# A change to a kernel

A Trainium2 kernel in raw Bass. Each change is traced through the code before it is run; then its result is given, and at the end why.

## The inputs

The reference program's inputs, by name, type and shape:

~~~text
x: float32 [4, 256, 256]
cond_2048: float32 [4, 256]
L0_cond_rms_weight: float32 [256]
L0_cond_Wk: float32 [256, 256]
L0_cond_Wo: float32 [256, 256]
L0_cond_ln_gamma: float32 [256]
L0_cond_ln_beta: float32 [256]
L0_ffn_Wr: float32 [256, 8]
L0_ffn_We: float32 [8, 256, 256]
L0_ffn_be: float32 [8, 256]
~~~

## The kernel

This version passes the check below. Lines that stand in the diff are not repeated here, as marked.

~~~python
from contextlib import ExitStack
import concourse.bass as bass
from concourse import mybir
# ... lines 4 to 13 stand in the diff
    cond: bass.AP,
    rms_weight: bass.AP,
    Wk: bass.AP,
    Wo: bass.AP,
    ln_gamma: bass.AP,
    ln_beta: bass.AP,
    Wr: bass.AP,
    We: bass.AP,
    be: bass.AP,
    out: bass.AP,
):
    B, S, H = x.shape
    E, _, F = We.shape
    N_BLOCKS = 8
    LAYER = 1
    EPS = 1e-6
    T = B * S // P
    C = H // P
    NB = B * N_BLOCKS
    PB = P // NB
    BP = P // B
# ... lines 35 to 40 stand in the diff
    out_v = out.rearrange("b s h -> (b s) h").rearrange("(p t) h -> p t h", t=T)
    halves = "(c p) -> c p"
    ctx = ExitStack()
    with ctx:
        def sb(name, shape, dt=F32):
            return ctx.enter_context(nc.sbuf_tensor(name, shape, dt))
        def sem(name):
            return ctx.enter_context(nc.semaphore(name))
        x_sb = sb("x_sb", [P, T, H])
        x1 = sb("x1", [P, T, H])
        out_sb = sb("out_sb", [P, T, F])
        wk_sb = sb("wk_sb", [P, C, H])
        wo_sb = sb("wo_sb", [P, C, H])
        wkT = sb("wkT", [P, C, H])
        woT = sb("woT", [P, C, H])
        vec_rows = sb("vec_rows", [4 * C, P])
        vec = sb("vec", [P, 4 * C])
        kq = sb("kq", [P, C])
        u_sb = sb("u_sb", [P, C])
        x_pair = sb("x_pair", [P, 2, 2, H])
        x_sum = sb("x_sum", [P, H])
        blkT = sb("blkT", [P, C, NB])
        to_sum = sb("to_sum", [P, C, 2, NB])
        proj_sb = sb("proj_sb", [P, H])
        k_ln = sb("k_ln", [P, NB])
        k_rstd = sb("k_rstd", [P, NB])
        score = sb("score", [P, NB])
        score_max = sb("score_max", [P, B])
        score_c = sb("score_c", [P, NB])
        prob = sb("prob", [P, NB])
        prob_sum = sb("prob_sum", [P, B])
        prob_rec = sb("prob_rec", [P, B])
        weighted = sb("weighted", [P, C, NB])
        attended = sb("attended", [P, C, B])
        att_bc = sb("att_bc", [P, C, P])
        ident = sb("ident", [P, P])
        ones = sb("ones", [P, P])
        blk_sel = sb("blk_sel", [P, NB])
        iota_e = sb("iota_e", [P, E])
        eps = sb("eps", [P, 1])
        stats = sb("stats", [P, T, 6])
        mv = sb("mv", [P, T, 2])
        v_ln = sb("v_ln", [P, T])
        y0 = sb("y0", [P, T])
        y_a = sb("y_a", [P, T])
        y_b = sb("y_b", [P, T])
        y_c = sb("y_c", [P, T])
        rstd = sb("rstd", [P, T])
        z = sb("z", [P, 2, H])
        h32 = sb("h32", [P, 2, C, P])
        h_hi = sb("h_hi", [P, 2, C, P], F32R)
        h_lo = sb("h_lo", [P, 2, C, P], F32R)
        we_sb = sb("we_sb", [P, E, C, F])
# ... lines 94 to 103 stand in the diff
        is_2nd = sb("is_2nd", [P, 2, E])
        e_2nd = sb("e_2nd", [P, 2, 1])
        e_den = sb("e_den", [P, 2, 1])
        e_rec = sb("e_rec", [P, 2, 1])
        e_both = sb("e_both", [P, 2, E])
        gates = sb("gates", [P, 2, E])
        gates_3 = sb("gates_3", [P, 2, 3 * Q])
        gatesT = sb("gatesT", [3 * Q, 2, P], F32R)
        acc = sb("acc", [P, 2, F])
        stage = sb("stage", [P, 2, 5, F])
        part = sb("part", [P, 2, 4, F])
# ... lines 115 to 123 stand in the diff
        vecT_ready, vec_ready = sem("vecT_ready"), sem("vec_ready")
        wkT_raw, wkT_ready = sem("wkT_raw"), sem("wkT_ready")
        woT_raw, woT_ready = sem("woT_raw"), sem("woT_ready")
        kq_ready, u_raw, u_ready = sem("kq_ready"), sem("u_raw"), sem("u_ready")
        x_sum_ready, blk_raw, blk_ready = sem("x_sum_ready"), sem("blk_raw"), sem("blk_ready")
        keys_ready, key_sq_ready, ub_ready, key_sums_ready = (
# ... lines 130 to 139 stand in the diff
            sem("logits_ready"), sem("top_ready"), sem("e_ready"), sem("gates_ready"))
        parts_ready = sem("parts_ready")
        gatesT_raw, gatesT_ready = sem("gatesT_raw"), sem("gatesT_ready")
# ... lines 143 to 149 stand in the diff
        @block.sync
# ... lines 151 to 166 stand in the diff
            nc.gpsimd.iota(iota_e[:], pattern=[[1, E]], base=0, channel_multiplier=0,
                           allow_small_or_imprecise_dtypes=True)
            pool.wait_ge(pool_done, 1)
            nc.gpsimd.affine_select(out=ident[:], in_=ones[:], compare_op=ALU.is_equal, fill=0.0, base=0,
                                    pattern=[[-1, P]], channel_multiplier=1)
            nc.gpsimd.affine_select(out=blk_sel[:], in_=ones[:, 0:NB], compare_op=ALU.is_ge, fill=0.0, base=0,
                                    pattern=[[-PB, NB]], channel_multiplier=1).then_inc(pool_done, 1)
# ... lines 174 to 186 stand in the diff
            for t in range(2, T):
                nc.gpsimd.tensor_add(x1[:, t], x_sb[:, t], proj_sb[:]).then_inc(x1_ready, 1)
            SUMS = 4
            def sum_up(t, s, done):
                pool.wait_ge(bank_free[1], t + 1)
                nc.gpsimd.tensor_add(part[:, s, 0], stage[:, s, 0], stage[:, s, 1]).then_inc(pool_done, 1)
                pool.wait_ge(bank_free[2], t + 1)
                pool.wait_ge(pool_done, done + 1)
                nc.gpsimd.tensor_add(part[:, s, 1], acc[:, s], part[:, s, 0]).then_inc(pool_done, 1)
                pool.wait_ge(bias_staged, t + 1)
                pool.wait_ge(pool_done, done + 2)
                nc.gpsimd.tensor_add(part[:, s, 2], stage[:, s, 2], part[:, s, 1]).then_inc(pool_done, 1)
                pool.wait_ge(bank_free[3], t + 1)
                pool.wait_ge(pool_done, done + 3)
# ... lines 201 to 213 stand in the diff
                nc.scalar.copy(we_hi[:, e], we_sb[:, e]).then_inc(we_hi_ready, 1)
            act.wait_ge(wkT_raw, 1)
# ... lines 216 to 232 stand in the diff
                nc.scalar.activation(v_ln[:, t0:t1], mv[:, t0:t1, 1], ACT.Ln, bias=eps[:]).then_inc(act_done, 1)
                act.wait_ge(act_done, k + 1)
                nc.scalar.activation(y0[:, t0:t1], v_ln[:, t0:t1], ACT.Exp, scale=-0.5).then_inc(y0_ready, 1)
            def scale_shift(u, s):
                act.wait_ge(zT_ready, u + 1)
                if not isinstance(u, int) or u >= 2:
                    act.wait_ge(lo_ready, u - 1)
                for c in range(C):
                    last = nc.scalar.activation(h32[:, s, c], ps_zT[:, c * P:(c + 1) * P], ACT.Identity,
                                                bias=vec[:, C + c:C + c + 1], scale=vec[:, c:c + 1])
                last.then_inc(h_ready, 1)
            def second_gate(u, s):
                act.wait_ge(top_ready, u + 1)
                nc.scalar.activation(e_2nd[:, s], top_v[:, s, 0:1], ACT.Exp, bias=top_v[:, s, 1:2],
                                     scale=-1.0).then_inc(e_ready, 1)
            def copy_gatesT(t, s):
                act.wait_ge(gatesT_raw, t + 1)
                nc.scalar.activation(gatesT[:, s], ps_small[0:3 * Q, GATES_T], ACT.Identity).then_inc(gatesT_ready, 1)
            def gated(t, s, n, k):
                act.wait_ge(bank_ready[n], t + 1)
                for j in range(EB):
                    e = EB * n + j
                    last = nc.scalar.activation(stage[:, s, k + j], ring[n][:, j * F:(j + 1) * F], ACT.Copy,
                                                scale=gates[:, s, e:e + 1])
                last.then_inc(bank_free[n], 1)
            def stage_bias(t, s):
                act.wait_ge(bias_ready, t + 1)
                nc.scalar.activation(stage[:, s, 2], ps_bias[:, 0:F], ACT.Identity).then_inc(bias_staged, 1)
            act.wait_ge(x1_0_ready, 1)
            nc.scalar.activation(proj_sb[:], ps_proj[:, 0:H], ACT.Identity).then_inc(proj_copied, 1)
            rstd_start(1, 0, 1)
            act.wait_ge(vec_ready, 1)
            act.wait_ge(zT_ready, 1)
# ... lines 266 to 273 stand in the diff
                if isinstance(t, int) and t == 0:
                    second_gate(0, 0)
                copy_gatesT(t, s)
                if not isinstance(t, int) or t >= 2:
# ... lines 278 to 288 stand in the diff
                step(2 * i, 0, False)
                step(2 * i + 1, 1, False)
            step(T - 2, 0, False)
# ... lines 292 to 302 stand in the diff
            dve.wait_ge(vecT_ready, 1)
            nc.vector.tensor_copy(vec[:], bank[2][:, 0:4 * C]).then_inc(vec_ready, 1)
            dve.wait_ge(vec_ready, 1)
            nc.vector.tensor_tensor(kq[:], vec[:, 2 * C:3 * C], vec[:, 3 * C:4 * C], ALU.mult).then_inc(kq_ready, 1)
            dve.wait_ge(x_in[2], 16)
            link(nc.vector.tensor_add(x_pair[:, 1], x_pair[:, 0], x_sb[:, 4:6]))
            dve.wait_ge(x_in[3], 16)
            link(nc.vector.tensor_add(x_pair[:, 0], x_pair[:, 1], x_sb[:, 6:8]))
            nc.vector.tensor_add(x_sum[:], x_pair[:, 0, 0], x_pair[:, 0, 1]).then_inc(x_sum_ready, 1)
            dve.wait_ge(u_raw, 1)
            nc.vector.tensor_copy(u_sb[:], bank[3][:, 0:C]).then_inc(u_ready, 1)
            dve.wait_ge(u_ready, 1)
            dve.wait_ge(blk_raw, 1)
            nc.vector.tensor_copy(blkT[:].rearrange("p c n -> p (c n)"), bank[4][:, 0:C * NB]).then_inc(blk_ready, 1)
            dve.wait_ge(blk_ready, 1)
            for c in range(C):
                last = nc.vector.tensor_scalar(to_sum[:, c, 1], blkT[:, c], u_sb[:, c:c + 1], None, ALU.mult)
# ... lines 320 to 329 stand in the diff
            link(nc.vector.tensor_reduce(score_max[:], score[:].rearrange(by_seq, b=B), AX_X, ALU.max))
            nc.vector.tensor_tensor(score_c[:].rearrange(by_seq, b=B), score[:].rearrange(by_seq, b=B),
# ... lines 332 to 344 stand in the diff
                                    prob_rec[:].unsqueeze(1).unsqueeze(3).to_broadcast([P, C, B, BP]),
                                    ALU.mult).then_inc(att_ready, 1)
            def token_stats(tiles):
                for t in tiles:
                    last = nc.vector.bn_stats(stats[:, t], x1[:, t])
                link(last)
                for t in tiles:
                    last = nc.vector.bn_aggr(mv[:, t], stats[:, t])
                last.then_inc(var_ready, 1)
            def refine(k, t0, t1):
                ts = slice(t0, t1)
                dve.wait_ge(var_ready, k)
                dve.wait_ge(y0_ready, k)
                link(nc.vector.tensor_tensor(y_a[:, ts], y0[:, ts], y0[:, ts], ALU.mult))
                link(nc.vector.scalar_tensor_tensor(out=y_b[:, ts], in0=mv[:, ts, 1], scalar=EPS, in1=y_a[:, ts],
                                                    op0=ALU.add, op1=ALU.mult))
                link(nc.vector.tensor_scalar(y_c[:, ts], y_b[:, ts], -0.5, 1.5, ALU.mult, ALU.add))
                link(nc.vector.tensor_tensor(rstd[:, ts], y0[:, ts], y_c[:, ts], ALU.mult))
            def normalise(u, s):
                if not isinstance(u, int) or u >= 2:
                    dve.wait_ge(zT_ready, u - 1)
                nc.vector.tensor_scalar(z[:, s], x1[:, u], mv[:, u, 0:1], rstd[:, bass.ds(u, 1)],
                                        ALU.subtract, ALU.mult).then_inc(z_ready, 1)
            def split(u, s):
                dve.wait_ge(h_ready, u + 1)
                if isinstance(u, int) and u == 0:
                    dve.wait_ge(h0_ready, 1)
                if not isinstance(u, int) or u >= 2:
                    dve.wait_ge(bank_ready[BANKS - 1], u - 1)
# ... lines 374 to 420 stand in the diff
            token_stats([0])
            dve.wait_ge(proj_copied, 1)
            link(nc.vector.tensor_add(x1[:, 1], x_sb[:, 1], proj_sb[:]))
            refine(1, 0, 1)
            normalise(0, 0)
            token_stats([1])
            dve.wait_ge(zT_ready, 1)
            nc.vector.tensor_scalar(h32[:, 0, 1], bank[5][:, 0:P], vec[:, 1:2], vec[:, C + 1:C + 2], ALU.mult,
                                    ALU.add).then_inc(h0_ready, 1)
# ... lines 430 to 467 stand in the diff
                for c in range(C):
                    for k in range(C):
# ... lines 470 to 479 stand in the diff
            pe.wait_ge(kq_ready, 1)
            for c in range(C):
                for k in range(C):
                    last = nc.tensor.matmul(bank[3][:, c:c + 1], wk_sb[:, k, c * P:(c + 1) * P], kq[:, k:k + 1],
                                            start=(k == 0), stop=(k == C - 1))
            last.then_inc(u_raw, 1)
            pe.wait_ge(x_sum_ready, 1)
            for c in range(C):
                last = nc.tensor.matmul(bank[4][:, c * NB:(c + 1) * NB], x_sum[:, c * P:(c + 1) * P], blk_sel[:],
                                        start=True, stop=True)
            last.then_inc(blk_raw, 1)
            pe.wait_ge(blk_ready, 1)
            pe.wait_ge(wkT_ready, 1)
            for k in range(C):
                for c in range(C):
                    last = nc.tensor.matmul(bank[5][:, k * NB:(k + 1) * NB], wkT[:, c, k * P:(k + 1) * P], blkT[:, c],
                                            start=(c == 0), stop=(c == C - 1))
            last.then_inc(keys_ready, 1)
            pe.wait_ge(ub_ready, 1)
            pe.wait_ge(key_sq_ready, 1)
            for c in range(C):
# ... lines 501 to 506 stand in the diff
                last = nc.tensor.matmul(ps_proj[:, 0:H], att_bc[:, c], woT[:, c], start=(c == 0), stop=(c == C - 1))
            last.then_inc(proj_ready, 1)
            def transpose_tile(u, s):
                pe.wait_ge(z_ready, u + 1)
                for c in range(C):
                    dst = bank[5][:, 0:P] if c and isinstance(u, int) and u == 0 else ps_zT[:, c * P:(c + 1) * P]
# ... lines 513 to 527 stand in the diff
                nc.tensor.transpose(ps_small[0:3 * Q, GATES_T], gates_3[:, s], ident[:]).then_inc(gatesT_raw, 1)
            def bias(t, s):
                pe.wait_ge(gatesT_ready, t + 1)
                if not isinstance(t, int) or t >= 1:
                    pe.wait_ge(bias_staged, t)
                else:
                    pe.wait_ge(be_ready, 1)
                nc.tensor.matmul(ps_bias[:, 0:F], gatesT[:, s], be_3[:], start=True, stop=True).then_inc(bias_ready, 1)
            def experts(t, s, n, between=()):
# ... lines 537 to 543 stand in the diff
                                           start=(k == 0), stop=(k == TERMS - 1))
                    if k == TERMS - 1:
                        ins.then_inc(bank_ready[n], 1)
                    for at, issue in between:
# ... lines 548 to 563 stand in the diff
            with pe.Fori(1, PAIRS - 1) as i:
                step(2 * i, 0, False)
                step(2 * i + 1, 1, False)
            step(T - 2, 0, False)
            step(T - 1, 1, True)
_INS = ['x', 'cond_2048', 'L0_cond_rms_weight', 'L0_cond_Wk', 'L0_cond_Wo', 'L0_cond_ln_gamma', 'L0_cond_ln_beta',
        'L0_ffn_Wr', 'L0_ffn_We', 'L0_ffn_be']
_OUTS = [((4, 256, 256), 'float32')]
def kernel(**inputs):
    import numpy as _np
    import concourse.bacc as _bacc
    from concourse import mybir as _mybir
    from concourse.bass_utils import run_bass_kernel_spmd as _run
    nc = _bacc.Bacc("TRN2", target_bir_lowering=False, num_devices=1)
    arrays, args = {}, []
    for name in _INS:
        a = _np.ascontiguousarray(inputs[name])
        arrays[f"in_{name}_dram"] = a
        args.append(nc.dram_tensor(f"in_{name}_dram", a.shape, _mybir.dt.from_np(a.dtype), kind="ExternalInput").ap())
    for i, (shape, dtype) in enumerate(_OUTS):
        dt = _mybir.dt.from_np(_np.dtype(dtype))
        args.append(nc.dram_tensor(f"out_{i}_dram", shape, dt, kind="ExternalOutput").ap())
    adaln_ffn_kernel(nc, *args)
    r = _run(nc, [arrays], core_ids=[0])
    got = tuple(r.results[0][f"out_{i}_dram"] for i in range(len(_OUTS)))
    return got[0]
~~~

## The check

Each version is built for the chip and then run in the instruction-level simulator with its race detector on. The run must end, and the outputs must be finite and agree with the reference within bounds. A version can fail by a data race, a semaphore race, a deadlock, NaN or inf, wrong values, a read of memory that it has not written, or a refusal by the build. The simulator fills memory that was never written with NaN and refuses most reads of bytes that still belong to an earlier tile. The race detector takes semaphore waits and drains, with what follows from them, as order. Queue order serves between TensorE's matmuls and transposes, except in the row-tile case below; on another engine it does not order a compute instruction's write after an earlier compute instruction's read, whatever the distance. It also counts as data races, when nothing orders them, two engines on one PSUM bank and 32-partition quadrant, reads included; two matmuls from different row tiles of one tiling mode into one bank and quadrant; and two Pool instructions in which different Q7 cores both read or both write the same 16 partitions, the cores being counted from each operand's start partition. A wait on an engine's compute instruction covers its earlier compute instructions. Most reads of SBUF or PSUM bytes last written under another tensor's name are refused, padding included.

## Change 1, to the kernel above

~~~diff
--- before.py
+++ after.py
@@ -4,10 +4,20 @@
 P = 128
 F32 = mybir.dt.float32
 F32R = mybir.dt.float32r
+BF16 = mybir.dt.bfloat16
 U32 = mybir.dt.uint32
 ALU = mybir.AluOpType
 ACT = mybir.ActivationFunctionType
 AX_X = mybir.AxisListType.X
+class Counted:
+    def __init__(self, engine, semaphore):
+        self.engine, self.semaphore, self.value = engine, semaphore, 0
+    def mark(self, instruction):
+        instruction.then_inc(self.semaphore, 1)
+        self.value = self.value + 1
+        return self.value
+    def link(self, instruction):
+        self.engine.wait_ge(self.semaphore, self.mark(instruction))
 def adaln_ffn_kernel(
     nc: bass.Bass,
     x: bass.AP,
@@ -35,6 +45,8 @@
     BANKS = E * F // 512
     EB = E // BANKS
     PAIRS = T // 2
+    LO_DVE = (0, 4)
+    WARM = (6, 10, 6)
     Q = 32
     assert C == 2 and F == 256 and BANKS == 4 and EB == 2 and T == 8
     x_v = x.rearrange("b s h -> (b s) h").rearrange("(p t) h -> p t h", t=T)
@@ -94,10 +106,11 @@
         we_hi = sb("we_hi", [P, E, C, F], F32R)
         we_lo = sb("we_lo", [P, E, C, F], F32R)
         wr_sb = sb("wr_sb", [P, C, E])
-        wr_hi = sb("wr_hi", [P, C, E], F32R)
-        wr_lo = sb("wr_lo", [P, C, E], F32R)
+        wr_2 = sb("wr_2", [P, C, 2, E], F32R)
         be_sb = sb("be_sb", [3 * Q, F])
         be_3 = sb("be_3", [3 * Q, F], F32R)
+        logits = sb("logits", [P, 2, E])
+        warm = sb("warm", [P, 512], BF16)
         top_v = sb("top_v", [P, 2, 8])
         top_i = sb("top_i", [P, 2, 8], U32)
         is_1st = sb("is_1st", [P, 2, E])
@@ -115,9 +128,11 @@
         bank = [ctx.enter_context(nc.psum_tensor(f"bank{n}", [P, 512], F32)) for n in range(8)]
         ring = bank[0:BANKS]
         ps_zT, ps_bias, ps_small, ps_proj = bank[4], bank[5], bank[6], bank[7]
-        LOGITS, GATES_T = slice(0, E), slice(P, 2 * P)
+        LOGITS, GATES_T = slice(0, 2 * E), slice(P, 2 * P)
         x_in = [sem(f"x_in{i}") for i in range(PAIRS)]
-        wk_in, wo_in, vec_in, wr_in, be_in = sem("wk_in"), sem("wo_in"), sem("vec_in"), sem("wr_in"), sem("be_in")
+        wk_in, wo_in, vec_in, wr_in, be_in = (sem("wk_in"), sem("wo_in"), sem("vec_in"), sem("wr_in"),
+                                             sem("be_in"))
+        affine_in = sem("affine_in")
         we_in = [sem(f"we_in{e}") for e in range(E)]
         const_ready = sem("const_ready")
         pool_done, dve_done, act_done = sem("pool_done"), sem("dve_done"), sem("act_done")
@@ -130,10 +145,12 @@
             sem("keys_ready"), sem("key_sq_ready"), sem("ub_ready"), sem("key_sums_ready"))
         x1_0_ready, proj_copied, x1_ready = sem("x1_0_ready"), sem("proj_copied"), sem("x1_ready")
         h0_ready, zeros_ready, be_ready = sem("h0_ready"), sem("zeros_ready"), sem("be_ready")
+        warm_ready, logits_summed = sem("warm_ready"), sem("logits_summed")
         k_rstd_ready, score_ready, prob_ready = sem("k_rstd_ready"), sem("score_ready"), sem("prob_ready")
         att_ready, proj_ready = sem("att_ready"), sem("proj_ready")
         var_ready, y0_ready = sem("var_ready"), sem("y0_ready")
-        wr_ready, we_hi_ready, we_lo_ready = sem("wr_ready"), sem("we_hi_ready"), sem("we_lo_ready")
+        wr_ready, we_hi_ready, we_lo_ready, we_lo_dve = (
+            sem("wr_ready"), sem("we_hi_ready"), sem("we_lo_ready"), sem("we_lo_dve"))
         z_ready, zT_ready, h_ready = sem("z_ready"), sem("zT_ready"), sem("h_ready")
         hi_ready, lo_ready = sem("hi_ready"), sem("lo_ready")
         logits_ready, top_ready, e_ready, gates_ready = (
@@ -143,7 +160,12 @@
         bias_ready, bias_staged = sem("bias_ready"), sem("bias_staged")
         bank_ready = [sem(f"bank_ready{n}") for n in range(BANKS)]
         bank_free = [sem(f"bank_free{n}") for n in range(BANKS)]
+        part_ready, last_ready = sem("part_ready"), sem("last_ready")
         out_ready, stored = sem("out_ready"), sem("stored")
+        def expert_ps(t, e):
+            if isinstance(t, int) and t == T - 1 and e == E - 1:
+                return ring[0], 0
+            return ring[e // EB], e % EB * F
         block = ctx.enter_context(nc.Block())
         def half(vector, row):
             return vec_rows[C * row:C * (row + 1), :], vector.rearrange(halves, p=P)
@@ -151,16 +173,20 @@
         def _(sp):
             for i in range(PAIRS):
                 sp.dma_start(x_sb[:, 2 * i:2 * i + 2, :], x_v[:, 2 * i:2 * i + 2, :]).then_inc(x_in[i], 16)
-            for n in range(BANKS):
-                for e in range(EB * n, EB * (n + 1)):
-                    sp.dma_start(we_sb[:, e], We[e].rearrange("(c p) f -> p c f", p=P)).then_inc(we_in[e], 16)
-            with sp.Fori(0, PAIRS) as i:
+            sp.dma_start(wo_sb[:], Wo.rearrange("(c p) h -> p c h", p=P)).then_inc(wo_in, 16)
+            for e in range(E):
+                sp.dma_start(we_sb[:, e], We[e].rearrange("(c p) f -> p c f", p=P)).then_inc(we_in[e], 16)
+            with sp.Fori(0, PAIRS - 1) as i:
                 sp.wait_ge(out_ready, 2 * i + 2)
                 sp.dma_start(out_v[:, bass.ds(2 * i, 2), :], out_sb[:, bass.ds(2 * i, 2), :]).then_inc(stored, 16)
-            sp.wait_ge(stored, 16 * PAIRS)
+            for t in (T - 2, T - 1):
+                sp.wait_ge(out_ready, t + 1)
+                sp.dma_start(out_v[:, t, :], out_sb[:, t, :]).then_inc(stored, 16)
+            sp.wait_ge(stored, 16 * (PAIRS + 1))
         @block.gpsimd
         def _(pool):
             nc.gpsimd.memset(ones[:], 1.0).then_inc(pool_done, 1)
+            nc.gpsimd.memset(warm[:].bitcast(U32), 0).then_inc(warm_ready, 1)
             nc.gpsimd.memset(eps[:], EPS)
             nc.gpsimd.memset(be_sb[:], 0.0)
             nc.gpsimd.memset(gates_3[:], 0.0).then_inc(zeros_ready, 1)
@@ -174,13 +200,15 @@
             pool.wait_ge(pool_done, 2)
             nc.gpsimd.affine_select(out=blk_sel[:], in_=blk_sel[:], compare_op=ALU.is_ge, fill=0.0, base=PB - 1,
                                     pattern=[[PB, NB]], channel_multiplier=-1).then_inc(const_ready, 1)
-            for row, vector in enumerate((ln_gamma, ln_beta, rms_weight, cond[LAYER])):
-                pool.dma_start(*half(vector, row)).then_inc(vec_in, 16)
+            for row, vector in enumerate((ln_gamma, ln_beta)):
+                pool.dma_start(*half(vector, row)).then_inc(affine_in, 16)
             pool.wait_ge(zeros_ready, 1)
             for q in range(3):
                 pool.dma_start(be_sb[q * Q:q * Q + E, :], be).then_inc(be_in, 16)
             pool.dma_start(wr_sb[:], Wr.rearrange("(c p) e -> p c e", p=P)).then_inc(wr_in, 16)
             for e in range(E):
+                if e in LO_DVE:
+                    continue
                 pool.wait_ge(we_hi_ready, e + 1)
                 nc.gpsimd.tensor_sub(we_lo[:, e], we_sb[:, e], we_hi[:, e].bitcast(F32)).then_inc(we_lo_ready, 1)
             pool.wait_ge(proj_copied, 1)
@@ -201,13 +229,20 @@
                 nc.gpsimd.tensor_add(part[:, s, 3], stage[:, s, 3], part[:, s, 2]).then_inc(pool_done, 1)
                 pool.wait_ge(pool_done, done + 4)
                 nc.gpsimd.tensor_add(out_sb[:, t, :], stage[:, s, 4], part[:, s, 3]).then_inc(out_ready, 1)
-            with pool.Fori(0, PAIRS) as i:
+            with pool.Fori(0, PAIRS - 1) as i:
                 sum_up(2 * i, 0, 2 + SUMS * (2 * i))
                 sum_up(2 * i + 1, 1, 2 + SUMS * (2 * i + 1))
+            sum_up(T - 2, 0, 2 + SUMS * (T - 2))
+            pool.wait_ge(bank_free[1], T)
+            nc.gpsimd.tensor_add(part[:, 1, 0], stage[:, 1, 0], stage[:, 1, 1]).then_inc(pool_done, 1)
+            pool.wait_ge(bias_staged, T)
+            pool.wait_ge(pool_done, 2 + SUMS * (T - 1) + 1)
+            nc.gpsimd.tensor_add(part[:, 1, 1], stage[:, 1, 2], part[:, 1, 0]).then_inc(part_ready, 1)
         @block.scalar
         def _(act):
             act.dma_start(wk_sb[:], Wk.rearrange("(c p) h -> p c h", p=P)).then_inc(wk_in, 16)
-            act.dma_start(wo_sb[:], Wo.rearrange("(c p) h -> p c h", p=P)).then_inc(wo_in, 16)
+            for row, vector in enumerate((rms_weight, cond[LAYER])):
+                act.dma_start(*half(vector, 2 + row)).then_inc(vec_in, 16)
             nc.scalar.preload_act_table_set("natural_log_exp_and_others")
             def high_weights(e):
                 act.wait_ge(we_in[e], 16)
@@ -216,17 +251,19 @@
             nc.scalar.activation(wkT[:].rearrange("p c h -> p (c h)"), bank[0][:], ACT.Identity).then_inc(wkT_ready, 1)
             act.wait_ge(woT_raw, 1)
             nc.scalar.activation(woT[:].rearrange("p c h -> p (c h)"), bank[1][:], ACT.Identity).then_inc(woT_ready, 1)
+            high_weights(0)
             act.wait_ge(keys_ready, 1)
             nc.scalar.activation(to_sum[:, :, 0], bank[5][:, 0:C * NB].rearrange("p (c n) -> p c n", c=C),
                                  ACT.Square).then_inc(key_sq_ready, 1)
+            high_weights(1)
             act.wait_ge(key_sums_ready, 1)
             nc.scalar.activation(k_ln[:], bank[6][:, 0:NB], ACT.Ln, bias=eps[:], scale=1.0 / H).then_inc(act_done, 1)
             act.wait_ge(act_done, 1)
             nc.scalar.activation(k_rstd[:], k_ln[:], ACT.Exp, scale=-0.5).then_inc(k_rstd_ready, 1)
-            high_weights(0)
+            high_weights(2)
             act.wait_ge(score_ready, 1)
             nc.scalar.activation(prob[:], score_c[:], ACT.Exp).then_inc(prob_ready, 1)
-            for e in range(1, 5):
+            for e in range(3, E):
                 high_weights(e)
             def rstd_start(k, t0, t1):
                 act.wait_ge(var_ready, k)
@@ -266,8 +303,7 @@
             nc.scalar.activation(h32[:, 0, 0], ps_zT[:, 0:P], ACT.Identity, bias=vec[:, C:C + 1],
                                  scale=vec[:, 0:1]).then_inc(h_ready, 1)
             rstd_start(2, 1, 2)
-            for e in range(5, E):
-                high_weights(e)
+            rstd_start(3, 2, 4)
             def step(t, s, last):
                 if not last:
                     scale_shift(t + 1, 1 - s)
@@ -278,11 +314,11 @@
                     act.wait_ge(out_ready, t - 1)
                 gated(t, s, 1, 0)
                 if isinstance(t, int) and t == 0:
-                    rstd_start(3, 2, T)
+                    rstd_start(4, 4, T)
+                stage_bias(t, s)
                 if not last:
                     second_gate(t + 1, 1 - s)
-                stage_bias(t, s)
-                gated(t, s, 3, 3)
+                    gated(t, s, 3, 3)
             step(0, 0, False)
             step(1, 1, False)
             with act.Fori(1, PAIRS - 1) as i:
@@ -292,11 +328,8 @@
             step(T - 1, 1, True)
         @block.vector
         def _(dve):
-            links = [0]
-            def link(ins):
-                links[0] += 1
-                ins.then_inc(dve_done, 1)
-                dve.wait_ge(dve_done, links[0])
+            own = Counted(dve, dve_done)
+            link, mark = own.link, own.mark
             dve.wait_ge(x_in[0], 16)
             dve.wait_ge(x_in[1], 16)
             link(nc.vector.tensor_add(x_pair[:, 0], x_sb[:, 0:2], x_sb[:, 2:4]))
@@ -320,10 +353,14 @@
             last.then_inc(ub_ready, 1)
             dve.wait_ge(wr_in, 16)
             dve.wait_ge(be_in, 16 * 3)
-            nc.vector.tensor_copy(wr_hi[:], wr_sb[:])
+            nc.vector.tensor_copy(wr_2[:, :, 0], wr_sb[:])
             link(nc.vector.tensor_copy(be_3[:], be_sb[:]))
-            nc.vector.tensor_sub(wr_lo[:], wr_sb[:], wr_hi[:].bitcast(F32)).then_inc(wr_ready, 1)
+            nc.vector.tensor_sub(wr_2[:, :, 1], wr_sb[:], wr_2[:, :, 0].bitcast(F32)).then_inc(wr_ready, 1)
             nc.vector.tensor_sub(be_3[Q:2 * Q], be_sb[Q:2 * Q], be_3[Q:2 * Q].bitcast(F32)).then_inc(be_ready, 1)
+            def low_weights(e):
+                dve.wait_ge(we_hi_ready, e + 1)
+                nc.vector.tensor_sub(we_lo[:, e], we_sb[:, e], we_hi[:, e].bitcast(F32)).then_inc(we_lo_dve, 1)
+            low_weights(LO_DVE[0])
             dve.wait_ge(k_rstd_ready, 1)
             link(nc.vector.tensor_tensor(score[:], bank[6][:, NB:2 * NB], k_rstd[:], ALU.mult))
             by_seq = "p (b n) -> p b n"
@@ -332,13 +369,12 @@
                                     score_max[:].unsqueeze(2).to_broadcast([P, B, N_BLOCKS]),
                                     ALU.subtract).then_inc(score_ready, 1)
             dve.wait_ge(prob_ready, 1)
-            nc.vector.tensor_reduce(prob_sum[:], prob[:].rearrange(by_seq, b=B), AX_X, ALU.add).then_inc(dve_done, 1)
-            link(nc.vector.tensor_tensor(weighted[:], blkT[:], prob[:].unsqueeze(1).to_broadcast([P, C, NB]),
-                                         ALU.mult))
-            links[0] += 1
-            dve.wait_ge(dve_done, links[0])
-            nc.vector.reciprocal(prob_rec[:], prob_sum[:]).then_inc(dve_done, 1)
-            links[0] += 1
+            summed = mark(nc.vector.tensor_reduce(prob_sum[:], prob[:].rearrange(by_seq, b=B), AX_X, ALU.add))
+            weighed = mark(nc.vector.tensor_tensor(weighted[:], blkT[:], prob[:].unsqueeze(1).to_broadcast([P, C, NB]),
+                                                   ALU.mult))
+            dve.wait_ge(dve_done, summed)
+            mark(nc.vector.reciprocal(prob_rec[:], prob_sum[:]))
+            dve.wait_ge(dve_done, weighed)
             link(nc.vector.tensor_reduce(attended[:], weighted[:].rearrange("p c (b n) -> p c b n", b=B), AX_X, ALU.add))
             nc.vector.tensor_tensor(att_bc[:].rearrange("p c (b r) -> p c b r", b=B),
                                     attended[:].unsqueeze(3).to_broadcast([P, C, B, BP]),
@@ -374,47 +410,42 @@
                 nc.vector.tensor_copy(h_hi[:, s], h32[:, s]).then_inc(hi_ready, 1)
                 dve.wait_ge(hi_ready, u + 1)
                 nc.vector.tensor_sub(h_lo[:, s], h32[:, s], h_hi[:, s].bitcast(F32)).then_inc(lo_ready, 1)
-            def top_two(u, s, done):
+            def top_two(u, s):
+                dve.wait_ge(logits_ready, u + 1)
+                nc.vector.tensor_reduce(logits[:, s], ps_small[:, LOGITS].rearrange("p (a e) -> p e a", a=2), AX_X,
+                                        ALU.add).then_inc(logits_summed, 1)
                 dve.wait_ge(const_ready, 1)
-                dve.wait_ge(logits_ready, u + 1)
-                nc.vector.max(top_v[:, s], ps_small[:, LOGITS]).then_inc(top_ready, 1)
+                dve.wait_ge(logits_summed, u + 1)
+                nc.vector.max(top_v[:, s], logits[:, s]).then_inc(top_ready, 1)
                 dve.wait_ge(const_ready, 1)
                 dve.wait_ge(top_ready, u + 1)
-                nc.vector.max_index(top_i[:, s], top_v[:, s], ps_small[:, LOGITS]).then_inc(dve_done, 1)
-                dve.wait_ge(dve_done, done + 1)
+                link(nc.vector.max_index(top_i[:, s], top_v[:, s], logits[:, s]))
                 nc.vector.tensor_scalar(is_1st[:, s], iota_e[:], top_i[:, s, 0:1], None, ALU.is_equal)
-                nc.vector.tensor_scalar(is_2nd[:, s], iota_e[:], top_i[:, s, 1:2], None,
-                                        ALU.is_equal).then_inc(dve_done, 1)
-            def gate(u, s, done):
+                return mark(nc.vector.tensor_scalar(is_2nd[:, s], iota_e[:], top_i[:, s, 1:2], None, ALU.is_equal))
+            def gate(u, s, placed):
                 dve.wait_ge(e_ready, u + 1)
-                dve.wait_ge(dve_done, done + 2)
-                nc.vector.tensor_scalar(e_den[:, s], e_2nd[:, s], 1.0, None, ALU.add).then_inc(dve_done, 1)
-                nc.vector.scalar_tensor_tensor(out=e_both[:, s], in0=is_2nd[:, s], scalar=e_2nd[:, s], in1=is_1st[:, s],
-                                               op0=ALU.mult, op1=ALU.add)
-                dve.wait_ge(dve_done, done + 3)
-                nc.vector.reciprocal(e_rec[:, s], e_den[:, s]).then_inc(dve_done, 1)
-                dve.wait_ge(dve_done, done + 4)
+                added = mark(nc.vector.tensor_scalar(e_den[:, s], e_2nd[:, s], 1.0, None, ALU.add))
+                dve.wait_ge(dve_done, placed)
+                spread = mark(nc.vector.scalar_tensor_tensor(out=e_both[:, s], in0=is_2nd[:, s], scalar=e_2nd[:, s],
+                                                             in1=is_1st[:, s], op0=ALU.mult, op1=ALU.add))
+                dve.wait_ge(dve_done, added)
+                inverted = mark(nc.vector.reciprocal(e_rec[:, s], e_den[:, s]))
+                dve.wait_ge(dve_done, inverted)
                 nc.vector.tensor_scalar(gates[:, s], e_both[:, s], e_rec[:, s], None, ALU.mult).then_inc(gates_ready, 1)
                 dve.wait_ge(gates_ready, u + 1)
                 high = gates_3[:, s, 0:2 * Q].rearrange("p (q e) -> p q e", q=2)[:, :, 0:E]
-                nc.vector.tensor_copy(high.bitcast(F32R), gates[:, s].unsqueeze(1).to_broadcast([P, 2, E])).then_inc(dve_done, 1)
-                dve.wait_ge(dve_done, done + 5)
+                link(nc.vector.tensor_copy(high.bitcast(F32R), gates[:, s].unsqueeze(1).to_broadcast([P, 2, E])))
                 nc.vector.tensor_sub(gates_3[:, s, 2 * Q:2 * Q + E], gates[:, s], gates_3[:, s, 0:E]).then_inc(parts_ready, 1)
-            def add_gated(t, s, n, done):
+            def gated_sum(t, s, e, before, to):
+                ps, at = expert_ps(t, e)
+                return nc.vector.scalar_tensor_tensor(out=to, in0=ps[:, at:at + F], scalar=gates[:, s, e:e + 1],
+                                                      in1=before, op0=ALU.mult, op1=ALU.add)
+            def add_gated(t, s, n):
                 dve.wait_ge(bank_ready[n], t + 1)
-                for j in range(EB):
-                    e = EB * n + j
-                    before = x_sb[:, t] if e == 0 else acc[:, s]
-                    ins = nc.vector.scalar_tensor_tensor(out=acc[:, s], in0=ring[n][:, j * F:(j + 1) * F],
-                                                         scalar=gates[:, s, e:e + 1], in1=before,
-                                                         op0=ALU.mult, op1=ALU.add)
-                    if j < EB - 1:
-                        ins.then_inc(dve_done, 1)
-                        dve.wait_ge(dve_done, done + 1)
-                    else:
-                        ins.then_inc(bank_free[n], 1)
-            PREP = 5
-            SUMS = 2
+                e = EB * n
+                link(gated_sum(t, s, e, x_sb[:, t] if n == 0 else acc[:, s], acc[:, s]))
+                gated_sum(t, s, e + 1, acc[:, s], acc[:, s]).then_inc(bank_free[n], 1)
+                dve.wait_ge(bank_free[n], t + 1)
             dve.wait_ge(proj_ready, 1)
             nc.vector.tensor_add(x1[:, 0], x_sb[:, 0], ps_proj[:, 0:H]).then_inc(x1_0_ready, 1)
             dve.wait_ge(x1_0_ready, 1)
@@ -430,38 +461,46 @@
             split(0, 0)
             refine(2, 1, 2)
             normalise(1, 1)
-            base = links[0]
-            top_two(0, 0, base)
-            gate(0, 0, base)
-            links[0] += PREP
-            split(1, 1)
-            dve.wait_ge(x1_ready, T - 2)
-            token_stats(range(2, T))
-            refine(3, 2, T)
-            base = links[0]
-            def step(t, s, done, last):
-                first = isinstance(t, int) and t == 0
-                if not last and not first:
-                    normalise(t + 1, 1 - s)
+            dve.wait_ge(x1_ready, 2)
+            token_stats((2, 3))
+            def step(t, s, last):
+                if not last:
+                    split(t + 1, 1 - s)
+                if isinstance(t, int) and t == 0:
+                    placed = top_two(0, 0)
+                    refine(3, 2, 4)
+                    gate(0, 0, placed)
                 dve.wait_ge(gates_ready, t + 1)
                 if not isinstance(t, int) or t >= 2:
                     dve.wait_ge(out_ready, t - 1)
-                add_gated(t, s, 0, done)
-                if not last and not first:
-                    split(t + 1, 1 - s)
-                dve.wait_ge(bank_free[0], t + 1)
-                add_gated(t, s, 2, done + 1)
+                add_gated(t, s, 0)
+                if isinstance(t, int) and t == 0:
+                    dve.wait_ge(x1_ready, T - 2)
+                    token_stats(range(4, T))
+                if isinstance(t, int) and t == 1:
+                    refine(4, 4, T)
+                if not isinstance(t, int) or t < T - 2:
+                    normalise(t + 2, s)
+                add_gated(t, s, 2)
                 if not last:
-                    top_two(t + 1, 1 - s, done + 2)
-                    gate(t + 1, 1 - s, done + 2)
-            STEP = SUMS + PREP
-            step(0, 0, base, False)
-            step(1, 1, base + STEP, False)
+                    gate(t + 1, 1 - s, top_two(t + 1, 1 - s))
+            step(0, 0, False)
+            step(1, 1, False)
+            base, STEP = own.value, 8
             with dve.Fori(1, PAIRS - 1) as i:
-                step(2 * i, 0, base + STEP * (2 * i), False)
-                step(2 * i + 1, 1, base + STEP * (2 * i + 1), False)
-            step(T - 2, 0, base + STEP * (T - 2), False)
-            step(T - 1, 1, base + STEP * (T - 1), True)
+                own.value = base + 2 * STEP * (i - 1)
+                step(2 * i, 0, False)
+                step(2 * i + 1, 1, False)
+            own.value = base + 2 * STEP * (PAIRS - 2)
+            step(T - 2, 0, False)
+            assert own.value == base + 2 * STEP * (PAIRS - 2) + STEP
+            step(T - 1, 1, True)
+            dve.wait_ge(part_ready, 1)
+            link(nc.vector.tensor_add(acc[:, 1], acc[:, 1], part[:, 1, 1]))
+            dve.wait_ge(last_ready, 1)
+            link(gated_sum(T - 1, 1, E - 2, acc[:, 1], acc[:, 1]))
+            dve.wait_ge(last_ready, 2)
+            gated_sum(T - 1, 1, E - 1, acc[:, 1], out_sb[:, T - 1]).then_inc(out_ready, 1)
         @block.tensor
         def _(pe):
             def transpose_weights(dst, w):
@@ -470,10 +509,15 @@
                         last = nc.tensor.transpose(dst[:, c * H + k * P:c * H + (k + 1) * P],
                                                    w[:, k, c * P:(c + 1) * P], ident[:])
                 return last
+            def keep_warm(n):
+                for _ in range(n):
+                    nc.tensor.matmul(ring[BANKS - 1][:], warm[:, 0:P], warm[:], start=True, stop=True)
+            pe.wait_ge(warm_ready, 1)
             pe.wait_ge(const_ready, 1)
             pe.wait_ge(wk_in, 16)
             transpose_weights(bank[0], wk_sb).then_inc(wkT_raw, 1)
-            pe.wait_ge(vec_in, 16 * 4)
+            pe.wait_ge(vec_in, 16 * 2)
+            pe.wait_ge(affine_in, 16 * 2)
             nc.tensor.transpose(bank[2][:, 0:4 * C], vec_rows[:], ident[0:4 * C, 0:4 * C]).then_inc(vecT_ready, 1)
             pe.wait_ge(wo_in, 16)
             transpose_weights(bank[1], wo_sb).then_inc(woT_raw, 1)
@@ -501,6 +545,7 @@
                 last = nc.tensor.matmul(bank[6][:, 0:2 * NB], ones[:], to_sum[:, c].rearrange("p a n -> p (a n)"),
                                         start=(c == 0), stop=(c == C - 1))
             last.then_inc(key_sums_ready, 1)
+            keep_warm(WARM[0])
             pe.wait_ge(woT_ready, 1)
             pe.wait_ge(att_ready, 1)
             for c in range(C):
@@ -513,15 +558,16 @@
                     last = nc.tensor.transpose(dst, z[:, s, c * P:(c + 1) * P], ident[:])
                 last.then_inc(zT_ready, 1)
             TERMS = 3 * C
+            ROUTES = 2 * C
             def route(u, s, k):
-                c = k // 3
-                h, w = ((h_hi, wr_hi), (h_hi, wr_lo), (h_lo, wr_hi))[k % 3]
+                c, h = k // 2, (h_hi, h_lo)[k % 2]
                 if k == 0:
                     pe.wait_ge(lo_ready, u + 1)
                     if not isinstance(u, int) or u >= 1:
                         pe.wait_ge(gatesT_ready, u)
-                ins = nc.tensor.matmul(ps_small[:, LOGITS], h[:, s, c], w[:, c], start=(k == 0), stop=(k == TERMS - 1))
-                if k == TERMS - 1:
+                ins = nc.tensor.matmul(ps_small[:, LOGITS], h[:, s, c], wr_2[:, c].rearrange("p a e -> p (a e)"),
+                                       start=(k == 0), stop=(k == ROUTES - 1))
+                if k == ROUTES - 1:
                     ins.then_inc(logits_ready, 1)
             def transpose_gates(t, s):
                 pe.wait_ge(parts_ready, t + 1)
@@ -537,7 +583,9 @@
                 if not isinstance(t, int) or t >= 1:
                     pe.wait_ge(bank_free[n], t)
                 else:
-                    pe.wait_ge(we_lo_ready, EB * (n + 1))
+                    es = range(EB * (n + 1))
+                    pe.wait_ge(we_lo_ready, sum(e not in LO_DVE for e in es))
+                    pe.wait_ge(we_lo_dve, sum(e in LO_DVE for e in es))
                 terms = [(h, w, c) for c in range(C) for h, w in ((h_hi, we_hi), (h_hi, we_lo), (h_lo, we_hi))]
                 for k, (h, w, c) in enumerate(terms):
                     ins = nc.tensor.matmul(ring[n][:], h[:, s, c], w[:, EB * n:EB * (n + 1), c],
@@ -548,16 +596,32 @@
                         if at == k:
                             issue()
             def routing(u, s):
-                return [(k, lambda k=k: route(u, s, k)) for k in range(TERMS)]
+                return [(k, lambda k=k: route(u, s, k)) for k in range(ROUTES)]
+            def last_experts(t, s):
+                pe.wait_ge(bank_free[BANKS - 1], t)
+                pe.wait_ge(bank_free[0], t + 1)
+                for e in (E - 2, E - 1):
+                    ps, at = expert_ps(t, e)
+                    terms = [(h, w, c) for c in range(C) for h, w in ((h_hi, we_hi), (h_hi, we_lo), (h_lo, we_hi))]
+                    for k, (h, w, c) in enumerate(terms):
+                        ins = nc.tensor.matmul(ps[:, at:at + F], h[:, s, c], w[:, e, c],
+                                               start=(k == 0), stop=(k == TERMS - 1))
+                    ins.then_inc(last_ready, 1)
             def step(t, s, last):
                 first = isinstance(t, int) and t == 0
-                after0 = [(TERMS - 1, lambda: transpose_tile(t + 1, 1 - s))] * (not last)
-                experts(t, s, 0, (routing(0, 0) if first else []) + after0)
+                next_tile = [(2, lambda: transpose_tile(t + 1, 1 - s))] * (not last)
+                experts(t, s, 0, next_tile + (routing(0, 0) if first else []))
                 experts(t, s, 1, [(TERMS - 2, lambda: transpose_gates(t, s))])
-                experts(t, s, 2, [] if last else routing(t + 1, 1 - s))
-                experts(t, s, 3, [(1, lambda: bias(t, s))])
+                if last:
+                    experts(t, s, 2, [(2, lambda: bias(t, s))])
+                    last_experts(t, s)
+                else:
+                    experts(t, s, 2, routing(t + 1, 1 - s))
+                    experts(t, s, 3, [(1, lambda: bias(t, s))])
+            keep_warm(WARM[1])
             transpose_tile(0, 0)
             pe.wait_ge(wr_ready, 1)
+            keep_warm(WARM[2])
             pe.wait_ge(lo_ready, 1)
             step(0, 0, False)
             step(1, 1, False)
~~~

### Trace

1. Hunks in diff order.
   - Header: adds BF16 and `Counted`.
   - Constants: `LO_DVE = (0, 4)`, `WARM`.
   - Buffers: `wr_2`, `logits`, `warm`. LOGITS widens to 16 columns of bank 6.
   - Semaphores: `affine_in`, `warm_ready`, `logits_summed`, `we_lo_dve`, `part_ready`, `last_ready`.
   - `expert_ps` places expert 7 of tile 7 in bank 0.
   - Sync: the Wo load moves here, and the last two stores are split.
   - Pool: memset of `warm`, two vector loads instead of four, skips e in LO_DVE in the `we_lo` loop, and ends tile 7 with partial sums.
   - Scalar: two vector loads, `high_weights` spread earlier, four `rstd_start` groups, last bank 3 dropped.
   - Vector: `Counted`, `low_weights`, summed logits, reordered step, last experts.
   - Tensor: `keep_warm`, four routing matmuls, earlier `transpose_tile`, `last_experts`, and new waits on the `we_lo` halves.

2. `warm` is [128, 512] bf16, 1024 bytes per partition. The Pool memset through `bitcast(U32)` covers 256 words, so every byte is written under that name, and `pe.wait_ge(warm_ready, 1)` precedes every `keep_warm`. The output is 512 fp32 of bank 3. Does it collide with the Vector read of bank 3 into `u_sb`? That copy increments `u_ready`, Vector waits on it before `blk_ready`, and TensorE passed `blk_ready` before `keep_warm(WARM[0])`. Ordered; the later calls and the experts on bank 3 are all TensorE.

3. Vectors: Pool adds 32 to `affine_in` (rows 0 to 3) and Scalar adds 32 to `vec_in` (rows 4 to 7). TensorE waits for both totals before the transpose that reads `vec_rows`. Each wait is for the full count of its stream.

4. Bank 6: `route(u)` at k = 0 waits `gatesT_ready` >= u, so the Scalar copy of the previous GATES_T is finished before new logits are written. Vector's `tensor_reduce` of logits u precedes `parts_ready` u+1, and `transpose_gates` waits on that. `max` and `max_index` now read `logits` in SBUF, behind `logits_summed`. No two engines meet in bank 6 here.

5. Bank 4: `transpose_tile(t + 1)` now runs after term 2 of expert bank 0. Its earlier reader is Scalar's `scale_shift(t)`. `route(t)` waited for `lo_ready` t+1, which follows `h_ready` t+1; for t = 0 the explicit `pe.wait_ge(lo_ready, 1)` does it. Closed by that wait.

6. Vector counts: per step, `add_gated` links once for n = 0 and once for n = 2, giving 2. `top_two` marks 2 (`max_index`, `is_2nd`), and `gate` marks `added`, `spread`, `inverted` and the `high` copy, 4. The total is 8 = STEP. In the loop at i = 1, `own.value = base`; after six trips' worth of numbering for pairs 1 and 2, the value is base + 32 = `base + 2 * STEP * (PAIRS - 2)`. Step T-2 adds 8, so the assertion holds.

7. Statistics: `var_ready` goes 1 (tile 0), 2 (tile 1), 3 (tiles 2, 3), 4 (tiles 4 to 7). Scalar calls `rstd_start` with k = 1, 2, 3 before its steps and k = 4 within step 0. `refine(3, 2, 4)` precedes `normalise(2, 0)`, and `refine(4, 4, T)` in step 1 precedes `normalise(4)` in step 2. `x1_ready` reaches 2, then 6 = T - 2. Consistent.

8. `we_lo`: who produces each of the eight slices? Pool runs
   `if e in LO_DVE: continue`
   so it writes e = 1, 2, 3, 5, 6, 7 and raises `we_lo_ready` to 6. Slices 0 and 4 are left to Vector, through
   `nc.vector.tensor_sub(we_lo[:, e], ...).then_inc(we_lo_dve, 1)` in `low_weights`.
   The one call in the diff is `low_weights(LO_DVE[0])`, that is e = 0.

9. Could a call for e = 4 stand in lines left out? `low_weights` is a new name, so unaltered lines cannot call it, and any added call would appear as a plus line. The hunk offsets in the Vector block agree: -320,10 to +353,14 and -332,13 to +369,12 leave an offset of 36, which is that of -374 to +410; that hunk's 47 to 42 gives 31, that of -430 to +461; 38 to 46 gives 39, that of -470 to +509. No added line is hidden. So `we_lo_dve` ends at 1 and `we_lo[:, 4]` is never written.

10. Consumer: in `experts(0, 0, n)`, t is the int 0, so the else branch runs with `es = range(EB * (n + 1))`.
    - n = 0: es = 0, 1; waits `we_lo_ready` >= 1 and `we_lo_dve` >= 1. Both are met.
    - n = 1: es = 0 to 3; waits 3 and 1. Met.
    - n = 2: es = 0 to 5; waits `we_lo_ready` >= 4, met, and `pe.wait_ge(we_lo_dve, sum(e in LO_DVE for e in es))` with value 2. The semaphore stays at 1.

11. Can anything later raise it? Vector in step 0 passes `split(1, 1)`, then `top_two` and `gate`, since routing(0) was issued with bank 0. It does `add_gated(0, 0, 0)`, statistics and `normalise(2, 0)`, then `add_gated(0, 0, 2)` waits `bank_ready[2]` >= 1, which only the blocked TensorE can give. Scalar stops at `bias_ready` or earlier, Pool at `bias_staged`, and sync at `out_ready` >= 2. Every engine waits.

12. The tail: `last_experts` waits `bank_free[0]` >= 8 before reusing bank 0, and Vector adds `part` only after `part_ready`. These are never reached.

13. Ranking: the unmet wait for 2 on `we_lo_dve` is certain on every schedule and falls in the first tile. The missing write of `we_lo[:, 4]` would be an unwritten read, but the wait stands before that read. No race or build rule found in the printed lines comes earlier. The forecast is a hang at TensorE's third expert bank of tile 0.

Verdict before the run: it deadlocks (chance of passing: 3 in 100).

### Result

The version deadlocked.

~~~text
DeadlockException: Deadlock detected!
simulate(): machine quiescent with 13 timeline(s) still parked — deadlock:
  The program has branches, so an instruction said to be still to come may never run.
  Core 0: PE is stuck at I-942 (Matmult, kernel.py:591): we_lo_dve (Sem156) is 1 and must be >= 2. Everything found on this core that adds to it has run; DVE I-414 (TensorTensor, kernel.py:362) is the last in program order.
  Core 0: PL is stuck at I-1207 (FusedRegOps, just before kernel.py:223): bank_free2 (Sem177) is 0 and must be >= 1. DVE I-535 (TensorScalarPtr, kernel.py:441) would add 1, but comes 1 instruction after I-533, where DVE is stuck; 5 more instructions would add to it.
  Core
~~~

## Trying a fix

Steps 8 to 10 found it: PE waits at `we_lo_dve` >= 2, but the only call, `low_weights(LO_DVE[0])`, leaves it at 1; PL then parks on `bank_free2`. The message is cut after that. Vector must produce slice 4 before `add_gated(0, 0, 2)`; ahead of `proj_ready` is early enough.

~~~diff
--- before.py
+++ after.py
@@ -447,4 +447,5 @@
                 gated_sum(t, s, e + 1, acc[:, s], acc[:, s]).then_inc(bank_free[n], 1)
                 dve.wait_ge(bank_free[n], t + 1)
+            low_weights(LO_DVE[1])
             dve.wait_ge(proj_ready, 1)
             nc.vector.tensor_add(x1[:, 0], x_sb[:, 0], ps_proj[:, 0:H]).then_inc(x1_0_ready, 1)
~~~

The added call writes `we_lo[:, 4]` and brings `we_lo_dve` to 2. Its wait for `we_hi_ready` >= 5 is met by Scalar, whose calls for e = 3 and 4 need only `score_ready` and the loads, both earlier or independent. `dve_done` and the numbering of `Counted` are untouched. The remaining risk is a second fault in the later steps or the new tail, which the deadlock hid; their counts agree on recount. Chance of passing: 88 in 100.

The patched version passed the check.

The run confirms that the added call meets the wait and that no later step or tail line fails this check; it was not run on a chip. The patch cures the fault and keeps the split of `we_lo`. The added call's wait for `we_hi_ready` >= 5 now also stands before `x1[:, 0]` is formed, which without the call did not depend on expert 4's load. By reading, the code also allows the call just below `token_stats((2, 3))`, ahead of Vector's step 0; that place was not run.

## Why change 1 failed

The rule comes from the code and the message: a wait needs increments that add up to the value it names, and each slice taken from one engine needs a producer on another. Before the change Pool's loop produced all eight slices and raised `we_lo_ready` for each. A chip should hang too: the Trainium skill's page on debugging hangs lists unsatisfiable semaphore waits as a cause. The failing version was not run on a chip.

The trace in hindsight. The forecast was right, and by the true cause. Steps 8 to 10 decided it. Step 9's offsets recount correctly as 36, 31 and 39, so no added call was hidden.

Step 6 is false in "six trips' worth of numbering for pairs 1 and 2": `Fori(1, PAIRS - 1)` makes two trips, four steps; 4 times 8 gives the 32 it states.

Step 11 is false in "Pool at `bias_staged`": `sum_up` meets `pool.wait_ge(bank_free[2], t + 1)` first, and the message shows Pool stuck on `bank_free2`.

The first result settles the stop at the third expert bank of tile 0. The pass of the patched version shows that no second fault that this check finds lay behind it, in the tail of step 12 included.

To carry over. When work that one loop did is split between two engines, count each new semaphore's producing calls against the largest value any wait names, and check that each skipped index has a call on the other engine.
